# A change to a kernel

A Trainium2 kernel in Tile for eight cores. Each change is traced through the code before it is run; then its result is given, and at the end why.

## The inputs

From the reference program:

~~~python
kernel_name = 'mk_macaron_d2_jaxref_r8_62f761'
~~~

The reference program's inputs, by name, type and shape, before any split over the cores:

~~~text
L0_attn_x: bfloat16 [4, 512, 128]
L0_attn_qkv_w: bfloat16 [3072, 128]
L0_attn_out_w: bfloat16 [128, 1024]
L0_attn_bias_p: bfloat16 [16, 1, 1]
L0_attn_bias_a: bfloat16 [16, 1, 1]
L0_attn_rope_freqs: bfloat16 [32]
L0_ffn_gate_w: bfloat16 [32, 128]
L0_ffn_gate_b: bfloat16 [32]
L0_ffn_w1: bfloat16 [32, 129, 512]
L0_ffn_w2: bfloat16 [32, 513, 128]
L1_attn_Wq: bfloat16 [128, 128]
L1_attn_Wk: bfloat16 [128, 128]
L1_attn_Wv: bfloat16 [128, 128]
L1_attn_Wo: bfloat16 [128, 128]
L1_ffn_w_gate: bfloat16 [352, 128]
L1_ffn_w_up: bfloat16 [352, 128]
L1_ffn_w_down: bfloat16 [128, 352]
~~~

## The kernel

This version passes the check below. Lines that stand in the diff are not repeated here, as marked.

~~~python
import numpy as np
import concourse.bass as bass
from concourse import mybir
BF = mybir.dt.bfloat16
F32 = mybir.dt.float32
FR = mybir.dt.float32r
F16 = mybir.dt.float16
I32 = mybir.dt.int32
A = mybir.AluOpType
AF = mybir.ActivationFunctionType
AX = mybir.AxisListType
G = [list(range(8))]
EPS = 1e-5
MAGIC = 1.5 * 2.0**22
RTIE = 1.0 + 2.0**-21
def input_shard_spec():
    e8 = ("core_a", "core_b", "hbm")
    return {
        "L0_attn_x": (("core_a", "core_b"), None, None),
        "L0_attn_out_w": (None, "hbm"),
        "L0_attn_bias_p": ("hbm", None, None),
        "L0_attn_bias_a": ("hbm", None, None),
        "L0_ffn_w1": (e8, None, None),
        "L0_ffn_w2": (e8, None, None),
        "L1_attn_Wq": (None, "hbm"),
        "L1_attn_Wk": (None, "hbm"),
        "L1_attn_Wv": (None, "hbm"),
        "L1_attn_Wo": ("hbm", None),
    }
def _consts():
    r8 = np.sqrt(np.float64(8.0))
    slopes = np.array([2.0 ** (-0.5 * (i + 1)) for i in range(16)])
    c = np.zeros((128, 260), np.float32)
    c[:, 0:128] = np.eye(128)
    k = np.arange(128)
    c[:, 128:256] = np.where(k[:, None] <= k[None, :], 0.0, -1.0e5)
    c[:, 256] = np.where((k % 64) < 32, -1.0, 1.0)
    for i in range(4):
        c[32 * i + 8, 257], c[32 * i + 8, 258] = 1.0, -255.0
        c[32 * i + 9, 258] = 1.0
    q = np.zeros((2, 128, 4), np.float32)
    for half in range(2):
        for g in range(2):
            for i in range(4):
                s = slopes[half * 8 + g * 4 + i] * r8
                q[half, 32 * i + 8, 2 * g + 1] = s
                q[half, 32 * i + 9, 2 * g] = -s
                q[half, 32 * i + 9, 2 * g + 1] = 255.0 * s
    return c, q
def kernel(tc, ins, outs):
    nc = tc.nc
    out = outs[0]
    V, S, T, P = nc.vector, nc.scalar, nc.tensor, nc.gpsimd
    pid = nc.partition_id()
    half = pid % 2
    bat = pid // 2
# ... lines 57 to 74 stand in the diff
        S.dma_start(out=cst[:], in_=cst_d.ap())
        ident = cst[:, 0:128]
        gwb = ct([32, 128], BF, "gwb")
        nc.sync.dma_start(out=gwb[:], in_=ins["L0_ffn_gate_w"][:, :])
        w1 = ins["L0_ffn_w1"]
        w2 = ins["L0_ffn_w2"]
        w1sb = ct([128, 4, 512], BF, "w1sb")
        nc.sync.dma_start(out=w1sb[:], in_=w1[:, 0:128, :].rearrange("e d j -> d e j"))
        b1sb = ct([1, 4, 512], BF, "b1sb")
        nc.sync.dma_start(out=b1sb[:], in_=w1[:, 128:129, :].rearrange("e o j -> o e j"))
        w2sb = ct([128, 4, 4, 128], BF, "w2sb")
        for e in range(4):
            nc.sync.dma_start(out=w2sb[:, e], in_=w2[e, 0:512, :].rearrange("(c j) o -> j c o", j=128))
        b2sb = ct([1, 4, 128], BF, "b2sb")
        nc.sync.dma_start(out=b2sb[:], in_=w2[:, 512:513, :].rearrange("e o j -> o e j"))
        wqkv = ct([128, 3, 4, 128], BF, "wqkv")
        for j in range(3):
            P.dma_start(
                out=wqkv[:, j],
                in_=ins["L0_attn_qkv_w"][bass.ds(half * 512 + j * 1024, 512), :].rearrange("(t p) d -> p t d", p=128),
# ... lines 95 to 103 stand in the diff
        augq = ct([128, 4], F32, "augq")
        P.dma_start(out=augq[:], in_=aug_d.ap()[bass.ds(half, 1)].rearrange("a p c -> (a p) c"))
        wq1 = ct([128, 2, 64], BF, "wq1")
        nc.sync.dma_start(out=wq1[:, 0, :], in_=ins["L1_attn_Wq"][:, :])
        nc.sync.dma_start(out=wq1[:, 1, :], in_=ins["L1_attn_Wk"][:, :])
        wv1 = ct([128, 64], BF, "wv1")
        nc.sync.dma_start(out=wv1[:], in_=ins["L1_attn_Wv"][:, :])
        wo1b = ct([128, 2, 128], BF, "wo1b")
        P.memset(wo1b[:], 0.0)
        for g in range(2):
            for i in range(4):
                r = (g * 4 + i) * 8
                nc.sync.dma_start(out=wo1b[32 * i : 32 * i + 8, g, :], in_=ins["L1_attn_Wo"][r : r + 8, :])
        wgu = ct([88, 2, 4, 128], BF, "wgu")
        nc.sync.dma_start(out=wgu[:, 0], in_=ins["L1_ffn_w_gate"][:, :].rearrange("(t p) d -> p t d", p=88))
        nc.sync.dma_start(out=wgu[:, 1], in_=ins["L1_ffn_w_up"][:, :].rearrange("(t p) d -> p t d", p=88))
        wdb = ct([128, 352], BF, "wdb")
# ... lines 121 to 128 stand in the diff
        ones8 = ct([1, 8], BF, "ones8")
        P.memset(ones8[:], 1.0)
        x32 = ct([128, 4, 128], F32, "x32")
        V.tensor_copy(x32[:], xb[:])
        def layernorm(x, nt, xn):
            st = wp.tile([128, nt, 6], F32, name="lnst", tag="lnst")
            mv = wp.tile([128, nt, 2], F32, name="lnmv", tag="lnmv")
            for t in range(nt):
                V.bn_stats(st[:, t, :], x[:, t, :])
# ... lines 138 to 145 stand in the diff
            ps = mm_tile("xT")
            for t in range(nt):
                T.transpose(ps[:, t * 128 : t * 128 + 128], xn[:, t, :], ident)
            S.copy(xh, ps[:, 0 : nt * 128])
            V.tensor_tensor(xl, ps[:, 0 : nt * 128], xh, A.subtract)
        def quant(x, nb, np_, dst, floor, tag):
            big = tag == "w"
            am = wp.tile([np_, nb], F32, name="qam", tag=tag + "am")
            V.tensor_reduce(am[:], x, AX.X, A.max, apply_absolute_value=True)
            sc = wp.tile([np_, nb], F32, name="qsc", tag=tag + "sc")
            V.tensor_scalar(sc[:], am[:], 1.0 / 6.0, floor, A.mult, A.max)
            rs = wp.tile([np_, nb], F32, name="qrs", tag=tag + "rs")
            V.tensor_scalar(rs[:], sc[:], RTIE, None, A.mult)
            V.reciprocal(rs[:], rs[:])
            xn = wp.tile([np_, nb, 16], F32, name="qxn", tag="qr0" if big else tag + "xn", bufs=2 if big else 1)
            V.tensor_tensor(xn[:], x, rs[:].unsqueeze(2).to_broadcast([np_, nb, 16]), A.mult)
            c = wp.tile([np_, nb, 16], F32, name="qc", tag="qr1" if big else tag + "c", bufs=2 if big else 1)
            V.tensor_scalar(c[:].bitcast(I32), xn[:].bitcast(I32), 0x7F800000, None, A.bitwise_and)
            V.tensor_scalar(c[:], c[:], 1.0, MAGIC, A.max, A.mult)
            V.tensor_tensor(xn[:], xn[:], c[:], A.add)
            V.tensor_tensor(xn[:], xn[:], c[:], A.subtract)
# ... lines 167 to 173 stand in the diff
            lg = mm_tile("lg")
            T.matmul(lg[0:32, :], gwT[:], xh, start=True, stop=False)
            T.matmul(lg[0:32, :], gwT[:], xl, start=False, stop=True)
            v8 = wp.tile([32, 8], F32, name="v8", tag="v8")
            V.max(v8[:], lg[0:32, :])
            nm = wp.tile([32, 1], F32, name="nm", tag="nm")
            V.tensor_scalar(nm[:], v8[:, 0:1], -1.0, None, A.mult)
            ex = wp.tile([32, 512], F32, name="ex", tag="ex")
            sm = wp.tile([32, 1], F32, name="sm", tag="sm")
            S.activation(ex[:], lg[0:32, :], AF.Exp, bias=nm[:, 0:1], accum_out=sm[:])
            mk = wp.tile([32, 512], F32, name="mk", tag="mk")
            V.tensor_scalar(mk[:], lg[0:32, :], v8[:, 7:8], None, A.is_ge)
            rs = wp.tile([32, 1], F32, name="mrs", tag="mrs")
            V.reciprocal(rs[:], sm[:])
            M = wp.tile([32, 512], F32, name="M", tag="M")
            V.scalar_tensor_tensor(M[:], ex[:], rs[:, 0:1], mk[:], A.mult, A.mult)
            mt = mm_tile("mt")
            for t in range(4):
                T.transpose(mt[:, t * 32 : t * 32 + 32], M[:, t * 128 : t * 128 + 128], ident[0:32, 0:32])
            MT = wp.tile([128, 4, 32], F32, name="MT", tag="MT")
            V.tensor_copy(MT[:].rearrange("p t e -> p (t e)"), mt[:, 0:128])
            mg = mm_tile("mg")
            for t in range(4):
                T.matmul(mg[:, 0:32], xn[:, t, :], MT[:, t, :], start=(t == 0), stop=(t == 3))
            ms = wp.tile([128, 8, 4], F32, name="ms", tag="ms")
            V.tensor_copy(ms[:].rearrange("p a b -> p (a b)"), mg[:, 0:32])
            mr = wp.tile([128, 8, 4], F32, name="mr", tag="mr")
            with tc.collective(replica_groups=G, shared_outs=[mr[:]], sems=1) as cc:
                inc = cc.remote_dma_broadcast_einops(mr[:], ms[:], remote_sem=cc.sems[0], rearrange="R P S F -> S P R F")
                cc.wait_inc(cc.sems[0], inc, acquire=[mr[:]])
            mhl = wp.tile([128, 4, 2, 8], F16, name="mhl", tag="mhl")
            mre = mr[:].rearrange("p r e -> p e r")
            V.tensor_copy(mhl[:, :, 0, :], mre)
            V.tensor_tensor(mhl[:, :, 1, :], mre, mhl[:, :, 0, :], A.subtract)
            hp = mm_tile("hp")
            for ec in range(16):
                T.matmul(
                    hp[:, ec * 16 : ec * 16 + 16], b1sb[:, ec // 4, (ec % 4) * 128 : (ec % 4) * 128 + 128], onesz[:],
                    start=(ec == 0), stop=False, skip_group_check=True,
                )
            for ec in range(16):
                e, c = ec // 4, ec % 4
                T.matmul(
                    hp[:, ec * 16 : ec * 16 + 16], w1sb[:, e, c * 128 : c * 128 + 128],
                    mhl[:, e].rearrange("p a b -> p (a b)"), start=False, stop=(ec == 15), skip_group_check=True,
                )
            hs = wp.tile([128, 16, 8], F32, name="hs", tag="hs")
# ... lines 221 to 226 stand in the diff
            op = mm_tile("op")
            T.matmul(op[0:8, :], ones8[:], b2sb[:].rearrange("o e d -> o (e d)"), start=True, stop=False, skip_group_check=True)
            for e in range(4):
                for c in range(4):
                    for l in range(2):
                        T.matmul(
                            op[0:8, e * 128 : e * 128 + 128], hh[:, l, e * 4 + c, :], w2sb[:, e, c, :],
                            start=False, stop=(e == 3 and c == 3 and l == 1), skip_group_check=True,
                        )
            osb = wp.tile([8, 512], F32, name="osb", tag="osb")
            V.tensor_copy(osb[:], op[0:8, :])
            oall = wp.tile([32, 128], F32, name="oall", tag="oall")
            with tc.collective(replica_groups=G, shared_outs=[oall[:]], sems=1) as cc:
                inc = cc.remote_dma_broadcast_einops(
                    oall[:], osb[:], remote_sem=cc.sems[0], rearrange="R S (e d) -> S (R e) d", sizes={"e": 4}
# ... lines 242 to 276 stand in the diff
        V.tensor_copy(frq[:], frb[:])
        ang = wp.tile([128, 512], F32, name="ang", tag="ta", bufs=2)
        V.tensor_scalar(ang[:], pos[:], frq[:, 0:1], None, A.mult)
        nn = wp.tile([128, 512], F32, name="nn", tag="tb", bufs=2)
        V.tensor_scalar(nn[:], ang[:], float(1 / (2 * np.pi)), 1.5 * 2.0**23, A.mult, A.add)
        V.tensor_scalar(nn[:], nn[:], 1.5 * 2.0**23, None, A.subtract)
        C1 = 6.28125
        C2 = float(2 * np.pi - C1)
        V.scalar_tensor_tensor(ang[:], nn[:], -C1, ang[:], A.mult, A.add)
        V.scalar_tensor_tensor(ang[:], nn[:], -C2, ang[:], A.mult, A.add)
        V.tensor_scalar(nn[:], ang[:], float(np.pi / 2), float(-2 * np.pi), A.is_gt, A.mult)
        V.scalar_tensor_tensor(nn[:], ang[:], float(np.pi / 2), nn[:], A.add, A.add)
        PI = 3.1415925
        V.tensor_scalar(ang[:], ang[:], PI, -PI, A.min, A.max)
        V.tensor_scalar(nn[:], nn[:], PI, -PI, A.min, A.max)
        cosT = ct([128, 512], F32, "cosT")
        sinT = ct([128, 512], F32, "sinT")
# ... lines 294 to 323 stand in the diff
            T.matmul(vp[:], xl[:, t * 128 : t * 128 + 128], wT[:, 2, :], start=False, stop=True)
            vv = vp[:].rearrange("p (h f) -> p h f", f=64)
# ... lines 326 to 386 stand in the diff
        M, oall = moe(xn, xh[:], xl[:], 1)
        xo = ct([128, 2, 128], F32, "xo")
        V.tensor_copy(xo[:], x32[:, bass.ds(half * 2, 2), :])
        Mo = ct([32, 256], F32, "Mo")
        V.tensor_copy(Mo[:], M[:, bass.ds(half * 256, 256)])
        yp = mm_tile("yp2")
        for t in range(2):
            T.matmul(yp[:, t * 128 : t * 128 + 128], Mo[:, t * 128 : t * 128 + 128], oall[:], start=True, stop=True)
        xof = xo[:].rearrange("p t d -> p (t d)")
        V.scalar_tensor_tensor(xof, yp[:, 0:256], 0.5, xof, A.mult, A.add)
        wguT = ct([128, 2, 352], F32, "wguT")
        for j in range(2):
            wf = wp.tile([88, 4, 128], F32, name="wf", tag="ta", bufs=2)
            P.tensor_copy(wf[:], wgu[:, j])
            wqz = wp.tile([88, 4, 128], F32, name="wqz", tag="tb", bufs=2)
            quant(wf[:].rearrange("p t (b s) -> p (t b) s", s=16), 32, 88, wqz[:].rearrange("p t (b s) -> p (t b) s", s=16), 1e-12, "w")
            ps = mm_tile("wgp")
            for t in range(4):
                T.transpose(ps[:, t * 88 : t * 88 + 88], wqz[:, t, :], ident[0:88, 0:88])
            S.copy(wguT[:, j, :], ps[:, 0:352])
        wdf = ct([128, 352], F32, "wdf")
        P.tensor_copy(wdf[:], wdb[:])
        wdq = ct([128, 352], F32, "wdq")
        quant(wdf[:].rearrange("p (b s) -> p b s", s=16), 22, 128, wdq[:].rearrange("p (b s) -> p b s", s=16), 1e-12, "h")
        wdT = ct([128, 3, 128], F32, "wdT")
        KI = (128, 128, 96)
        ps = mm_tile("wdp")
        for t in range(3):
            T.transpose(ps[0 : KI[t], t * 128 : t * 128 + 128], wdq[:, t * 128 : t * 128 + KI[t]], ident)
        S.copy(wdT[:, 0:2, :].rearrange("p a b -> p (a b)"), ps[:, 0:256])
        S.copy(wdT[0:96, 2, :], ps[0:96, 256:384])
        xno = ct([128, 2, 128], F32, "xno")
        def ffn():
            layernorm(xo, 2, xno)
            xq = wp.tile([128, 2, 128], F32, name="xq", tag="xq")
            quant(xno[:].rearrange("p t (b s) -> p (t b) s", s=16), 16, 128, xq[:].rearrange("p t (b s) -> p (t b) s", s=16), 1e-12, "x")
            xp = mm_tile("xqT")
            for t in range(2):
# ... lines 425 to 431 stand in the diff
                    T.matmul(gu[:, j, 0:352], xqT[:, t * 128 : t * 128 + 128], wguT[:, j, :], start=True, stop=True)
                th = wp.tile([128, 352], F32, name="th", tag="th")
                S.activation(th[:], gu[:, 0, 0:352], AF.Tanh, scale=0.5)
                h = wp.tile([128, 352], F32, name="h", tag="h")
                V.scalar_tensor_tensor(h[:], th[:], 1.0, gu[:, 0, 0:352], A.add, A.mult)
                V.tensor_tensor(h[:], h[:], gu[:, 1, 0:352], A.mult)
                hq = wp.tile([128, 352], F32, name="hq", tag="hq")
                quant(h[:].rearrange("p (b s) -> p b s", s=16), 22, 128, hq[:].rearrange("p (b s) -> p b s", s=16), 2e-12, "h")
                hp = mm_tile("hqT")
                for i in range(3):
                    T.transpose(hp[0 : KI[i], i * 128 : i * 128 + 128], hq[:, i * 128 : i * 128 + KI[i]], ident)
                hqT = wp.tile([128, 3, 128], F32, name="hqTs", tag="hqTs")
                S.copy(hqT[:, 0:2, :].rearrange("p a b -> p (a b)"), hp[:, 0:256])
                S.copy(hqT[0:96, 2, :], hp[0:96, 256:384])
                for i in range(3):
                    T.matmul(
                        yp[:, t * 128 : t * 128 + 128], hqT[0 : KI[i], i, :], wdT[0 : KI[i], i, :], start=(i == 0), stop=(i == 2)
                    )
                V.scalar_tensor_tensor(xo[:, t, :], yp[:, t * 128 : t * 128 + 128], 0.25, xo[:, t, :], A.mult, A.add)
        ffn()
        wqp = ct([128, 2, 2, 128], BF, "wqp")
        P.memset(wqp[:], 0.0)
        for j in range(2):
            for g in range(2):
                P.tensor_copy(
                    wqp[:, j, g, :].rearrange("p (i f) -> p i f", f=32)[:, :, 0:8],
                    wq1[:, j, g * 32 : g * 32 + 32].rearrange("p (i f) -> p i f", f=8),
                )
        wo1 = ct([128, 2, 128], F32, "wo1")
        P.tensor_copy(wo1[:], wo1b[:])
        agk = ct([128, 512], F32, "agk")
        V.tensor_scalar(agk[:], pos[:], cst[:, 257:258], cst[:, 258:259], A.mult, A.add)
        agq = ct([128, 2, 512], F32, "agq")
        for g in range(2):
            V.tensor_scalar(agq[:, g, :], pos[:], augq[:, 2 * g : 2 * g + 1], augq[:, 2 * g + 1 : 2 * g + 2], A.mult, A.add)
        V1 = ct([128, 4, 8, 32], F32, "V1")
# ... lines 468 to 473 stand in the diff
        xall = wp.tile([128, 8, 512], F16, name="xall", tag="every")
        with tc.collective(replica_groups=G, shared_outs=[xall[:]], sems=1) as cc:
            inc = cc.remote_dma_broadcast_einops(
                xall[:], xhl[:].rearrange("p l f -> p (l f)"), remote_sem=cc.sems[0], repeat="R p f -> S p R f"
            )
            cc.wait_inc(cc.sems[0], inc, acquire=[xall[:]])
        for a in range(2):
            sl = xall[:, bass.ds(bat * 2 + a, 1), :].rearrange("p a f -> p (a f)")
            V.tensor_copy(xh[:, a * 256 : a * 256 + 256], sl[:, 0:256])
            V.tensor_copy(xl[:, a * 256 : a * 256 + 256], sl[:, 256:512])
        vp = mm_tile("v1p")
        for t in range(4):
            T.matmul(vp[:, t * 64 : t * 64 + 64], xh[:, t * 128 : t * 128 + 128], wv1[:], start=True, stop=False)
            T.matmul(vp[:, t * 64 : t * 64 + 64], xl[:, t * 128 : t * 128 + 128], wv1[:], start=False, stop=True)
        S.copy(
            V1[:, :, :, 0:8].rearrange("p t h f -> p (t h) f"),
            vp[:, 0:256].rearrange("p (th f) -> p th f", f=8),
        )
        zp = mm_tile("z1")
        zsb = wp.tile([128, 512], F32, name="zsb", tag="ysb")
        yT = wp.tile([128, 2, 512], F32, name="yT", tag="vl8")
        qk1 = wp.tile([128, 2, 2, 512], F32, name="qk1", tag="big8")
        for g in range(2):
            for j in range(2):
                pq = mm_tile("q1")
                T.matmul(pq[:], wqp[:, j, g, :], xh[:], start=True, stop=False)
# ... lines 500 to 507 stand in the diff
                    sc = ps_sc.tile([128, 2, 512], F32, name="sc1", tag="sc")
                    for i2 in range(2):
                        i = hp_ * 2 + i2
                        T.matmul(
                            sc[:, i2, q0:512], qk1[32 * i : 32 * i + 32, g, 1, q0 : q0 + 128],
                            qk1[32 * i : 32 * i + 32, g, 0, q0:512], start=True, stop=True, tile_position=(32 * i, 0),
                        )
                    V.tensor_tensor(
# ... lines 516 to 522 stand in the diff
                        T.matmul(
                            ao[32 * i : 32 * i + 32, q0:512], V1[:, kt, g * 4 + i, :], p1[:, i2, q0:512],
                            start=(kt == 0), stop=(kt == 3), tile_position=(0, 32 * i), skip_group_check=True,
                        )
                        T.matmul(
                            as_[32 * i : 32 * i + 32, q0:512], ones32[:], p1[:, i2, q0:512],
# ... lines 529 to 536 stand in the diff
        V.tensor_copy(zsb[:], zp[:])
        def add_own(every):
            ev = every[:].rearrange("p r (t d) -> p (r t) d", d=128)
            for a in range(2):
                V.tensor_tensor(xo[:], xo[:], ev[:, bass.ds(bat * 8 + 4 * a + half * 2, 2), :], A.add)
        pair_sum(zsb[:], add_own)
        ffn()
        ob = ct([128, 256], BF, "ob")
        V.tensor_copy(ob[:], xof)
        oall_ = wp.tile([128, 8, 256], BF, name="oall_", tag="every")
        with tc.collective(replica_groups=G, shared_outs=[oall_[:]], sems=1) as cc:
            inc = cc.remote_dma_broadcast_einops(oall_[:], ob[:], remote_sem=cc.sems[0], repeat="R p f -> S p R f")
            cc.wait_inc(cc.sems[0], inc, acquire=[oall_[:]])
        for b in range(4):
            eng = nc.sync if b % 2 == 0 else nc.scalar
            eng.dma_start(
                out=out[b].rearrange("(t p) d -> p t d", p=128),
                in_=oall_[:, 2 * b : 2 * b + 2, :].rearrange("p a (t d) -> p (a t) d", d=128),
            )
~~~

## The check

Each version is built for the chip and then run in the instruction-level simulator with its race detector on. The run must end, and the outputs must be finite and agree with the reference within bounds. A version can fail by a data race, a semaphore race, a deadlock, NaN or inf, wrong values, a read of memory that it has not written, or a refusal by the build. The simulator fills memory that was never written with NaN and refuses most reads of bytes that still belong to an earlier tile. Tile gives a tile its slot at its first write; tiles of one tag take their slots in the order in which the code first writes them, while other ready work may be reordered; a deadlock over slots is found when the kernel is built.

## Change 1, to the kernel above

~~~diff
--- before.py
+++ after.py
@@ -57,18 +57,28 @@
     cnp, qnp = _consts()
     cst_d = nc.inline_tensor(cnp, name="cst_main")
     aug_d = nc.inline_tensor(qnp, name="cst_aug")
-    f_d = nc.dram_tensor("toep_scratch", [8, 1024], F32)
     import contextlib
     with contextlib.ExitStack() as es:
         cp = es.enter_context(tc.sbuf_pool(name="const", bufs=1))
         wp = es.enter_context(tc.sbuf_pool(name="work", bufs=1))
         ps_sc = es.enter_context(tc.psum_pool(name="ps_sc", bufs=2))
         ps_acc = es.enter_context(tc.psum_pool(name="ps_acc", bufs=1))
-        ps_mm = es.enter_context(tc.psum_pool(name="ps_mm", bufs=2))
+        ps_mm = es.enter_context(tc.psum_pool(name="ps_mm", bufs=1))
         def ct(shape, dt, name):
             return cp.tile(shape, dt, name=name)
-        def mm_tile(name="mm"):
-            return ps_mm.tile([128, 512], F32, name=name, tag="mm")
+        mmc = [0]
+        def mm_tile(name="mm", dt=F32, slot=None):
+            if slot is None:
+                slot = mmc[0] % 2
+                mmc[0] += 1
+            return ps_mm.tile([128, 512 if dt == F32 else 1024], dt, name=name, tag="mm%d" % slot)
+        def act_tables(set_id, ap):
+            S.add_instruction(
+                mybir.InstLoadActFuncSet(
+                    act_func_set_id=set_id, name=nc.get_next_instruction_name(),
+                    ins=[S.lower_ap(ap)], outs=[S.lower_ap(ap)],
+                )
+            )
         xb = ct([128, 4, 128], BF, "xb")
         nc.sync.dma_start(out=xb[:], in_=ins["L0_attn_x"][0].rearrange("(t p) d -> p t d", p=128))
         cst = ct([128, 260], F32, "cst")
@@ -95,9 +105,10 @@
             )
         owb = ct([128, 4, 128], BF, "owb")
         nc.sync.dma_start(out=owb[:], in_=ins["L0_attn_out_w"][:, :].rearrange("d (t f) -> d t f", f=128))
-        pa = ct([8, 2], BF, "pa")
-        S.dma_start(out=pa[:, 0:1], in_=ins["L0_attn_bias_p"][:, :, 0])
-        S.dma_start(out=pa[:, 1:2], in_=ins["L0_attn_bias_a"][:, :, 0])
+        pa = ct([128, 2, 8], BF, "pa")
+        for j, nm_ in enumerate(("L0_attn_bias_p", "L0_attn_bias_a")):
+            src = ins[nm_][:, 0, 0]
+            S.dma_start(out=pa[:, j, :], in_=bass.AP(tensor=src.tensor, offset=src.offset, ap=[[0, 128], [1, 8]]))
         frb = ct([128, 1], BF, "frb")
         for i in range(4):
             S.dma_start(out=frb[32 * i : 32 * i + 32, :], in_=ins["L0_attn_rope_freqs"][:].unsqueeze(1))
@@ -121,8 +132,8 @@
         nc.sync.dma_start(out=wdb[:], in_=ins["L1_ffn_w_down"][:, :])
         identb = ct([128, 128], BF, "identb")
         P.tensor_copy(identb[:], ident)
-        mhalf = ct([128, 4], F32, "mhalf")
-        P.memset(mhalf[:], -0.5)
+        epsc = ct([128, 1], F32, "epsc")
+        V.memset(epsc[:], EPS)
         onesz = ct([1, 16], BF, "onesz")
         P.memset(onesz[:], 0.0)
         P.memset(onesz[:, 0:8], 1.0)
@@ -138,8 +149,8 @@
             for t in range(nt):
                 V.bn_aggr(mv[:, t, :], st[:, t, :])
             rs = wp.tile([128, nt], F32, name="lnrs", tag="lnrs")
-            V.tensor_scalar(rs[:], mv[:, :, 1], EPS, None, A.add)
-            P.tensor_tensor(rs[:], rs[:], mhalf[:, 0:nt], A.pow)
+            S.activation(rs[:], mv[:, :, 1], AF.Ln, bias=epsc[:, 0:1])
+            S.activation(rs[:], rs[:], AF.Exp, scale=-0.5)
             for t in range(nt):
                 V.tensor_scalar(xn[:, t, :], x[:, t, :], mv[:, t, 0:1], rs[:, t : t + 1], A.subtract, A.mult)
         def transpose_split(xn, nt, xh, xl):
@@ -167,7 +178,7 @@
             V.tensor_tensor(dst, xn[:], sc[:].unsqueeze(2).to_broadcast([np_, nb, 16]), A.mult)
         gwT = ct([128, 32], BF, "gwT")
         def prep_gate():
-            ps = ps_mm.tile([128, 1024], BF, name="gwps", tag="mm")
+            ps = mm_tile("gwps", BF)
             T.transpose(ps[:, 0:32], gwb[:], identb[0:32, 0:32])
             V.tensor_copy(gwT[:], ps[:, 0:32])
         def moe(xn, xh, xl, idx):
@@ -221,6 +232,7 @@
             V.tensor_reduce(hs[:], hp[:, 0:256].rearrange("p (a l r) -> p a r l", l=2, r=8), AX.X, A.add)
             hg = wp.tile([128, 16, 8], F32, name="hg", tag="hg")
             S.activation(hg[:], hs[:], AF.Gelu)
+            act_tables(6, hg[0:1, 0, 0:1])
             hh = wp.tile([128, 2, 16, 8], F16, name="hh", tag="hh")
             V.tensor_copy(hh[:, 0], hg[:])
             V.tensor_tensor(hh[:, 1], hg[:], hh[:, 0], A.subtract)
@@ -242,35 +254,6 @@
                 )
                 cc.wait_inc(cc.sems[0], inc, acquire=[oall[:]])
             return M, oall
-        prep_gate()
-        xn = ct([128, 4, 128], F32, "xn")
-        xh = ct([128, 512], F16, "xh")
-        xl = ct([128, 512], F16, "xl")
-        layernorm(x32, 4, xn)
-        transpose_split(xn, 4, xh[:], xl[:])
-        M, oall = moe(xn, xh[:], xl[:], 0)
-        yp = mm_tile("yp")
-        for t in range(4):
-            T.matmul(yp[:, t * 128 : t * 128 + 128], M[:, t * 128 : t * 128 + 128], oall[:], start=True, stop=True)
-        xf = x32[:].rearrange("p t d -> p (t d)")
-        V.scalar_tensor_tensor(xf, yp[:], 0.5, xf, A.mult, A.add)
-        wT = ct([128, 3, 512], BF, "wT")
-        wR = ct([128, 2, 512], BF, "wR")
-        for j in range(3):
-            ps = ps_mm.tile([128, 1024], BF, name="wtp", tag="mm")
-            for t in range(4):
-                T.transpose(ps[:, t * 128 : t * 128 + 128], wqkv[:, j, t, :], identb[:])
-            S.copy(wT[:, j, :], ps[:, 0:512])
-            if j < 2:
-                src = ps[:, 0:512].rearrange("p (h two f) -> p h two f", two=2, f=32)
-                dst = wR[:, j, :].rearrange("p (h two f) -> p h two f", two=2, f=32)
-                S.copy(dst[:, :, 0, :], src[:, :, 1, :])
-                S.copy(dst[:, :, 1, :], src[:, :, 0, :])
-        owT = ct([128, 4, 128], F32, "owT")
-        ps = ps_mm.tile([128, 1024], BF, name="owp", tag="mm")
-        for t in range(4):
-            T.transpose(ps[:, t * 128 : t * 128 + 128], owb[:, t, :], identb[:])
-        S.copy(owT[:].rearrange("p t d -> p (t d)"), ps[:, 0:512])
         pos = ct([128, 512], F32, "pos")
         P.iota(pos[:], [[1, 512]], base=0, channel_multiplier=0, allow_small_or_imprecise_dtypes=True)
         frq = ct([128, 1], F32, "frq")
@@ -294,30 +277,72 @@
         S.activation(cosT[:], nn[:], AF.Sin)
         S.activation(sinT[:], ang[:], AF.Sin)
         V.tensor_scalar(sinT[:], sinT[:], cst[:, 256:257], None, A.mult)
-        pac = ct([8, 2], F32, "pac")
-        V.tensor_scalar(pac[:], pa[:], 0.01, None, A.max)
-        V.tensor_scalar(pac[:, 0:1], pac[:, 0:1], -1.0, None, A.mult)
-        dist = wp.tile([8, 1024], F32, name="dist", tag="ee", bufs=2)
-        P.iota(dist[:], [[1, 1024]], base=-511, channel_multiplier=0, allow_small_or_imprecise_dtypes=True)
-        V.scalar_tensor_tensor(dist[:], dist[:], -1.0, dist[:], A.mult, A.max)
-        V.tensor_scalar(dist[:], dist[:], pac[:, 1:2], 1.0, A.mult, A.add)
-        P.tensor_tensor(dist[:], dist[:], pac[:, 0:1].to_broadcast([8, 1024]), A.pow)
-        P.dma_start(out=f_d.ap(), in_=dist[:])
-        Et = ct([128, 8, 896], F32, "Et")
-        for h in range(8):
-            fa = f_d.ap()
-            nc.sync.dma_start(
-                out=Et[:, h, :], in_=bass.AP(tensor=fa.tensor, offset=h * 1024, ap=[[1, 128], [1, 896]])
-            )
+        act_tables(6, sinT[0:1, 0:1])
+        prep_gate()
+        xn = ct([128, 4, 128], F32, "xn")
+        xh = ct([128, 512], F16, "xh")
+        xl = ct([128, 512], F16, "xl")
         layernorm(x32, 4, xn)
         transpose_split(xn, 4, xh[:], xl[:])
+        M, oall = moe(xn, xh[:], xl[:], 0)
+        yp = mm_tile("yp")
+        for t in range(4):
+            T.matmul(yp[:, t * 128 : t * 128 + 128], M[:, t * 128 : t * 128 + 128], oall[:], start=True, stop=True)
+        xf = x32[:].rearrange("p t d -> p (t d)")
+        V.scalar_tensor_tensor(xf, yp[:], 0.5, xf, A.mult, A.add)
+        wT = ct([128, 3, 512], BF, "wT")
+        wR = ct([128, 2, 512], BF, "wR")
+        for j in range(3):
+            ps = mm_tile("wtp", BF)
+            for t in range(4):
+                T.transpose(ps[:, t * 128 : t * 128 + 128], wqkv[:, j, t, :], identb[:])
+            S.copy(wT[:, j, :], ps[:, 0:512])
+            if j < 2:
+                src = ps[:, 0:512].rearrange("p (h two f) -> p h two f", two=2, f=32)
+                dst = wR[:, j, :].rearrange("p (h two f) -> p h two f", two=2, f=32)
+                S.copy(dst[:, :, 0, :], src[:, :, 1, :])
+                S.copy(dst[:, :, 1, :], src[:, :, 0, :])
+        owT = ct([128, 4, 128], F32, "owT")
+        ps = mm_tile("owp", BF)
+        for t in range(4):
+            T.transpose(ps[:, t * 128 : t * 128 + 128], owb[:, t, :], identb[:])
+        S.copy(owT[:].rearrange("p t d -> p (t d)"), ps[:, 0:512])
+        pac = ct([128, 2, 8], F32, "pac")
+        V.tensor_scalar(pac[:], pa[:], 0.01, None, A.max)
+        V.tensor_scalar(pac[:, 0, :], pac[:, 0, :], -8.0, None, A.mult)
+        dist = wp.tile([128, 896], F32, name="dist", tag="ee", bufs=4)
+        P.iota(dist[:], [[1, 896]], base=-384, channel_multiplier=-1, allow_small_or_imprecise_dtypes=True)
+        S.activation(dist[:], dist[:], AF.Abs)
+        Lt = ct([128, 8, 896], F32, "Lt")
+        for h in range(8):
+            S.activation(Lt[:, h, :], dist[:], AF.Ln, scale=pac[:, 1, h : h + 1], bias=1.0)
+            V.tensor_scalar(Lt[:, h, :], Lt[:, h, :], pac[:, 0, h : h + 1], None, A.mult)
         VH = ct([128, 4, 8, 128], FR, "VH")
+        onesf = ct([128, 128], F32, "onesf")
+        P.memset(onesf[:], 1.0)
+        for t in range(4):
+            P.tensor_copy(VH[:, t, :, 64:128], onesf[:, 0:64].unsqueeze(1).to_broadcast([128, 8, 64]))
+        gs = ct([128, 2], F32, "gs")
+        for j in range(2):
+            gp = mm_tile("gram")
+            for t in range(4):
+                w_ = wT[:, j, t * 128 : t * 128 + 128]
+                T.matmul(gp[:, t * 128 : t * 128 + 128], w_, w_, start=True, stop=True)
+            gj = wp.tile([128, 512], F32, name="gj", tag="ta", bufs=2)
+            S.activation(gj[:], gp[:], AF.Square, accum_out=gs[:, j : j + 1])
+        gp = mm_tile("gram")
+        T.matmul(gp[:, 0:2], onesf[:], gs[:], start=True, stop=True)
+        g2 = ct([128, 2], F32, "g2")
+        V.tensor_copy(g2[:], gp[:, 0:2])
+        uns = ct([128, 1], F32, "uns")
+        V.tensor_scalar(uns[:], g2[:, 0:1], g2[:, 1:2], float(60.0**4 / 2.0**16), A.mult, A.is_ge)
+        unsi = ct([128, 1], I32, "unsi")
+        V.tensor_copy(unsi[:], uns[:])
+        safe8 = ct([128, 1], F32, "safe8")
+        V.tensor_scalar(safe8[:], uns[:], -0.125, 0.125, A.mult, A.add)
+        layernorm(x32, 4, xn)
+        transpose_split(xn, 4, xh[:], xl[:])
         VL = wp.tile([128, 4, 8, 64], FR, name="VL", tag="vl8")
-        onesf = ct([128, 64], F32, "onesf")
-        P.memset(onesf[:], 1.0)
-        for kt in range(4):
-            for h in range(8):
-                P.tensor_copy(VH[:, kt, h, 64:128], onesf[:])
         for t in range(4):
             vp = mm_tile("vp")
             T.matmul(vp[:], xh[:, t * 128 : t * 128 + 128], wT[:, 2, :], start=True, stop=False)
@@ -326,61 +351,88 @@
             S.copy(VH[:, t, :, 0:64], vv)
             V.tensor_tensor(VL[:, t], vv, VH[:, t, :, 0:64].bitcast(F32), A.subtract)
         oT = wp.tile([128, 4, 512], F32, name="oT", tag="big8")
-        for pr in range(4):
+        def project(pr):
             rot = []
             for j in range(2):
-                pa_ = mm_tile("qa")
-                T.matmul(pa_[:], wT[:, j, pr * 128 : pr * 128 + 128], xh[:], start=True, stop=True)
-                pb_ = mm_tile("qb")
-                T.matmul(pb_[:], wR[:, j, pr * 128 : pr * 128 + 128], xh[:], start=True, stop=True)
-                ta = wp.tile([128, 512], F32, name="ta", tag="ta", bufs=2)
-                tb = wp.tile([128, 512], F32, name="tb", tag="tb", bufs=2)
-                V.tensor_tensor(ta[:], pa_[:], cosT[:], A.mult)
-                V.tensor_tensor(tb[:], pb_[:], sinT[:], A.mult)
+                tt = []
+                for w_, tab in ((wT, cosT), (wR, sinT)):
+                    p_ = mm_tile("qa", slot=0)
+                    T.matmul(p_[:], w_[:, j, pr * 128 : pr * 128 + 128], xh[:], start=True, stop=True)
+                    t_ = wp.tile([128, 512], F32, name="ta", tag="ta", bufs=2)
+                    V.tensor_tensor(t_[:], p_[:], tab[:], A.mult)
+                    tt.append(t_)
                 qr = wp.tile([128, 512], FR, name="qr%d" % j, tag="qr%d" % j, bufs=2)
-                P.tensor_tensor(qr[:], ta[:], tb[:], A.add)
+                P.tensor_tensor(qr[:], tt[0][:], tt[1][:], A.add)
                 rot.append(qr)
-            q_, k_ = rot
-            acc = [ps_acc.tile([128, 512], F32, name="acc%d" % i, tag="acc%d" % i) for i in range(2)]
-            for kt in range(4):
-                sc = ps_sc.tile([128, 2, 512], F32, name="sc", tag="sc")
+            return rot
+        def attn0(true_max):
+            yp = mm_tile("yo", slot=1)
+            rot = project(0)
+            for pr in range(4):
+                q_, k_ = rot
+                if true_max:
+                    mrow = wp.tile([1, 2, 512], F32, name="mrow", tag="mrow")
+                    mcol = wp.tile([128, 2, 4], F32, name="mcol", tag="mcol")
+                    for i in range(2):
+                        for t in range(4):
+                            sc = ps_sc.tile([128, 2, 512], F32, name="scm", tag="sc")
+                            T.matmul(
+                                sc[:, 0, :], q_[64 * i : 64 * i + 64, t * 128 : t * 128 + 128], k_[64 * i : 64 * i + 64, :],
+                                start=True, stop=True, tile_position=(64 * i, 0),
+                            )
+                            zz = wp.tile([128, 2, 512], F32, name="zm", tag="ee", bufs=4)
+                            V.tensor_tensor(zz[:, 0, :], sc[:, 0, :], Lt[:, 2 * pr + i, 384 - 128 * t : 896 - 128 * t], A.add)
+                            V.tensor_reduce(mcol[:, i, t : t + 1], zz[:, 0, :], AX.X, A.max, negate=True)
+                            mp = mm_tile("mp", slot=0)
+                            T.transpose(mp[0:1, 0:128], mcol[:, i, t : t + 1], ident)
+                            V.tensor_copy(mrow[:, i, t * 128 : t * 128 + 128], mp[0:1, 0:128])
+                acc = ps_acc.tile([128, 2, 512], F32, name="acc", tag="acc")
+                for kt in range(4):
+                    sc = ps_sc.tile([128, 2, 512], F32, name="sc", tag="sc")
+                    for i in range(2):
+                        T.matmul(
+                            sc[:, i, :], k_[64 * i : 64 * i + 64, kt * 128 : kt * 128 + 128], q_[64 * i : 64 * i + 64, :],
+                            start=True, stop=not true_max, tile_position=(64 * i, 0), skip_group_check=true_max,
+                        )
+                        if true_max:
+                            T.matmul(sc[:, i, :], onesf[0:1, :], mrow[:, i, :], start=False, stop=True, skip_group_check=True)
+                    zz = wp.tile([128, 2, 512], F32, name="zz", tag="ee", bufs=4)
+                    (P if kt == 1 else V).tensor_tensor(
+                        zz[:], sc[:], Lt[:, 2 * pr : 2 * pr + 2, 384 - 128 * kt : 896 - 128 * kt], A.add
+                    )
+                    pt = wp.tile([128, 2, 512], FR, name="pt", tag="pt", bufs=4)
+                    S.activation(pt[:], zz[:], AF.Exp, scale=0.125 if true_max else safe8[:, 0:1])
+                    if kt == 1 and pr < 3:
+                        rot = project(pr + 1)
+                    for i in range(2):
+                        h = 2 * pr + i
+                        T.matmul(acc[:, i, :], VH[:, kt, h, :], pt[:, i, :], start=(kt == 0), stop=False, skip_group_check=True)
+                        T.matmul(acc[0:64, i, :], VL[:, kt, h, :], pt[:, i, :], start=False, stop=(kt == 3), skip_group_check=True)
+                rc = wp.tile([64, 2, 512], F32, name="rc", tag="rc", bufs=2)
+                S.activation(rc[:], acc[64:128], AF.Ln)
+                S.activation(rc[:], rc[:], AF.Exp, scale=-1.0)
                 for i in range(2):
+                    V.tensor_tensor(oT[64 * i : 64 * i + 64, pr, :], acc[0:64, i, :], rc[:, i, :], A.mult)
+                for t in range(4):
                     T.matmul(
-                        sc[:, i, :], k_[64 * i : 64 * i + 64, kt * 128 : kt * 128 + 128], q_[64 * i : 64 * i + 64, :],
-                        start=True, stop=True, tile_position=(64 * i, 0),
+                        yp[:, t * 128 : t * 128 + 128], oT[:, pr, t * 128 : t * 128 + 128], owT[:, pr, :],
+                        start=(pr == 0 and t == 0), stop=(pr == 3), skip_group_check=True,
                     )
-                ee = wp.tile([128, 2, 512], F32, name="ee", tag="ee", bufs=2)
-                S.activation(ee[:], sc[:], AF.Exp, scale=0.125)
-                pt = wp.tile([128, 2, 512], FR, name="pt", tag="pt", bufs=2)
-                eb = Et[:, 2 * pr : 2 * pr + 2, 128 * kt : 128 * kt + 512]
-                er = bass.AP(tensor=eb.tensor, offset=eb.offset + 511, ap=[list(eb.ap[0]), list(eb.ap[1]), [-1, 512]])
-                V.tensor_tensor(pt[:], ee[:], er, A.mult)
-                for i in range(2):
-                    h = 2 * pr + i
-                    T.matmul(acc[i][:], VH[:, kt, h, :], pt[:, i, :], start=(kt == 0), stop=False, skip_group_check=True)
-                    T.matmul(acc[i][0:64, :], VL[:, kt, h, :], pt[:, i, :], start=False, stop=(kt == 3), skip_group_check=True)
-            for i in range(2):
-                rc = wp.tile([64, 512], F32, name="rc", tag="rc", bufs=2)
-                V.reciprocal(rc[:], acc[i][64:128, :])
-                V.tensor_tensor(oT[64 * i : 64 * i + 64, pr, :], acc[i][0:64, :], rc[:], A.mult)
+            V.tensor_copy(ysb[:], yp[:])
+        ysb = wp.tile([128, 512], F32, name="ysb", tag="ysb")
+        attn0(False)
+        flag = nc.values_load(unsi[0:1, 0:1], min_val=0, max_val=1)
+        with tc.If(flag > 0):
+            attn0(True)
+        def add_full(every):
+            V.tensor_tensor(xf, xf, every[:, bass.ds(bat * 2, 1), :].rearrange("p a f -> p (a f)"), A.add)
+            V.tensor_tensor(xf, xf, every[:, bass.ds(bat * 2 + 1, 1), :].rearrange("p a f -> p (a f)"), A.add)
         def pair_sum(parts, dst_fn):
             every = wp.tile([128, 8, 512], F32, name="every", tag="every")
             with tc.collective(replica_groups=G, shared_outs=[every[:]], sems=1) as cc:
                 inc = cc.remote_dma_broadcast_einops(every[:], parts, remote_sem=cc.sems[0], repeat="R p f -> S p R f")
                 cc.wait_inc(cc.sems[0], inc, acquire=[every[:]])
             dst_fn(every)
-        yp = mm_tile("yo")
-        for t in range(4):
-            for pr in range(4):
-                T.matmul(
-                    yp[:, t * 128 : t * 128 + 128], oT[:, pr, t * 128 : t * 128 + 128], owT[:, pr, :],
-                    start=(pr == 0), stop=(pr == 3),
-                )
-        ysb = wp.tile([128, 512], F32, name="ysb", tag="ysb")
-        V.tensor_copy(ysb[:], yp[:])
-        def add_full(every):
-            V.tensor_tensor(xf, xf, every[:, bass.ds(bat * 2, 1), :].rearrange("p a f -> p (a f)"), A.add)
-            V.tensor_tensor(xf, xf, every[:, bass.ds(bat * 2 + 1, 1), :].rearrange("p a f -> p (a f)"), A.add)
         pair_sum(ysb[:], add_full)
         layernorm(x32, 4, xn)
         transpose_split(xn, 4, xh[:], xl[:])
@@ -425,7 +477,7 @@
                 T.transpose(xp[:, t * 128 : t * 128 + 128], xq[:, t, :], ident)
             xqT = wp.tile([128, 256], F32, name="xqTs", tag="xqTs")
             S.copy(xqT[:], xp[:, 0:256])
-            yp = ps_acc.tile([128, 512], F32, name="ffy", tag="acc0")
+            yp = ps_acc.tile([128, 2, 512], F32, name="ffy", tag="acc")[:, 0, :]
             for t in range(2):
                 gu = ps_sc.tile([128, 2, 512], F32, name="gu", tag="sc")
                 for j in range(2):
@@ -468,6 +520,7 @@
         P.memset(V1[:], 0.0)
         ones32 = ct([128, 32], F32, "ones32")
         P.memset(ones32[:], 1.0)
+        act_tables(6, xo[0:1, 0, 0:1])
         layernorm(xo, 2, xno)
         xhl = ct([128, 2, 256], F16, "xhl")
         transpose_split(xno, 2, xhl[:, 0, :], xhl[:, 1, :])
@@ -500,8 +553,8 @@
                 T.matmul(pq[:], wqp[:, j, g, :], xl[:], start=False, stop=True)
                 V.tensor_tensor(qk1[:, g, j, :], pq[:], agq[:, g, :] if j == 0 else agk[:], A.add)
         for g in range(2):
-            ao = ps_acc.tile([128, 512], F32, name="ao", tag="acc0")
-            as_ = ps_acc.tile([128, 512], F32, name="as", tag="acc1")
+            aa = ps_acc.tile([128, 2, 512], F32, name="aa", tag="acc")
+            ao, as_ = aa[:, 0, :], aa[:, 1, :]
             for kt in range(4):
                 q0 = kt * 128
                 for hp_ in range(2):
@@ -516,7 +569,7 @@
                         sc[:, :, q0 : q0 + 128], sc[:, :, q0 : q0 + 128],
                         cst[:, 128:256].unsqueeze(1).to_broadcast([128, 2, 128]), A.add,
                     )
-                    p1 = wp.tile([128, 2, 512], F32, name="p1", tag="ee", bufs=2)
+                    p1 = wp.tile([128, 2, 512], F32, name="p1", tag="ee", bufs=4)
                     S.activation(p1[:, :, q0:512], sc[:, :, q0:512], AF.Exp, scale=float(1 / np.sqrt(8.0)))
                     for i2 in range(2):
                         i = hp_ * 2 + i2
@@ -529,8 +582,9 @@
                             start=(kt == 0), stop=(kt == 3), tile_position=(0, 32 * i), skip_group_check=True,
                         )
             rc = wp.tile([128, 512], F32, name="rc1", tag="rc1")
-            V.reciprocal(rc[:], as_[:])
-            V.tensor_tensor(yT[:, g, :], ao[:], rc[:], A.mult)
+            S.activation(rc[:], as_, AF.Ln)
+            S.activation(rc[:], rc[:], AF.Exp, scale=-1.0)
+            V.tensor_tensor(yT[:, g, :], ao, rc[:], A.mult)
         for t in range(4):
             for g in range(2):
                 T.matmul(zp[:, t * 128 : t * 128 + 128], yT[:, g, t * 128 : t * 128 + 128], wo1[:, g, :], start=(g == 0), stop=(g == 1))
~~~

### Trace

**Step 1. The hunks, in order.**
- Pools: `f_d` goes. `ps_mm` has bufs=1 and tags `mm0`/`mm1`, picked by a counter or by `slot=`. `act_tables` adds an activation-table load on ScalarE.
- `pa` becomes [128, 2, 8] through a step-0 DMA.
- `mhalf` gives way to `epsc`. In layernorm, Ln and Exp on ScalarE replace the Pool power.
- `gwps` goes through `mm_tile`. A table load follows Gelu.
- Layer 0 moves below the sin/cos tables.
- `Et` (exponentiated bias in DRAM scratch) becomes `Lt` (log bias). A gram test sets `unsi` and `safe8`.
- Attention becomes `project` and `attn0(true_max)`, with `acc` as one two-bank tile, `ee` and `pt` at 4 buffers, and a conditional second pass.
- `ffy`, `ao` and `as_` become views of the `acc` tag.
- `p1` gets bufs=4. The L1 reciprocal becomes Ln and Exp.

**Step 2. PSUM banks.** `sc` is [128, 2, 512] F32, which is 4096 bytes or two banks, and two buffers take four. `acc` takes two banks with one buffer. `mm0` and `mm1` take one bank each, the BF form being 1024 × 2 = 2048 bytes. The sum is 4 + 2 + 2 = 8 banks of eight, so PSUM fits exactly.

**Step 3. Do the `mm` slots deadlock?** `yp = mm_tile("yo", slot=1)` is first written after `pr` = 0 finishes its four `kt` trips, and is held until `V.tensor_copy(ysb[:], yp[:])`. Inside that span, `project` asks only for `slot=0`, and `mp` also asks for `slot=0`. At `pr` = 0, `kt` = 1, `project(1)` makes four tiles in `mm0`, each freed by its `V.tensor_tensor(t_[:], p_[:], tab[:], A.mult)`. At `pr` = 3 the guard `pr < 3` stops projection. No holder of `mm1` needs another `mm1`. For `zp = mm_tile("z1")`, the four `q1` tiles come after it in counter order, but its first write is the matmul with `yT` at the end, so it holds no slot while they pass. No cycle appears.

**Step 4. The rotating SBUF slots.** `rot` keeps one q and one k while `project(pr + 1)` makes another pair. `qr0` and `qr1` have two buffers each, so pair 0 in use and pair 1 pending fit. Pair 2 is made at `pr` = 1, `kt` = 1; it needs pair 0's slots, whose last readers are the score matmuls at `pr` = 0, `kt` = 3. Those are earlier in the code and do not wait for pair 2. `ta` has two buffers and both are released by the Pool add before the next `j`. This holds.

**Step 5. The Pool operands in attention.** The score tile is `sc = ps_sc.tile([128, 2, 512], F32, name="sc", tag="sc")`, from `ps_sc`, opened by `tc.psum_pool(name="ps_sc", bufs=2)`. It must be PSUM, since `T.matmul(sc[:, i, :], ...)` writes it. The next line is

`(P if kt == 1 else V).tensor_tensor(zz[:], sc[:], Lt[...], A.add)`

with `P = nc.gpsimd` from the head of the kernel. By hand, at `pr` = 0: `kt` = 0 picks V, with one PSUM input and one SBUF input, which is legal for VectorE. `kt` = 1 picks P, so GpSimd is given `sc[:]`, a PSUM operand, as its first input. `kt` = 2 and `kt` = 3 pick V again. The same happens at `pr` = 1, 2 and 3.

Could the operand really lie in SBUF? No: no copy of `sc` stands between the matmul and the add. Could engine choice be rerouted? The line names `nc.gpsimd` and not `nc.any`, so the engine is fixed. The Trainium skill's page "PSUM — Partial Sum Buffer" gives GpSimdE neither read nor write access to PSUM and states that a GpSimd op with a PSUM operand fails the back end's verifier. The condition is a Python value at build time, so the instruction is always emitted, even in the unconditional `attn0(False)`.

**Step 6. Other Pool work added.** `P.tensor_copy(VH[:, t, :, 64:128], onesf[...])` reads and writes SBUF. `P.tensor_tensor(qr[:], tt[0][:], tt[1][:], A.add)` takes `wp` tiles, which are SBUF. `P.iota(dist[:], ...)` writes SBUF. The illegal operand is confined to the `kt == 1` line.

**Step 7. The bias values.** `dist[p, x] = x - 384 - p`, then Abs. For key tile `kt` the slice starts at 384 − 128·kt, so column q gives |q − 128·kt − p|, the distance from query q to key 128·kt + p. At `kt` = 0 the range is 384 to 896, at `kt` = 3 it is 0 to 512; both are inside 896. `Lt` is −8·p·ln(1 + a·d), and scale 0.125 turns that into the log of the old factor. The bias agrees with the old product.

**Step 8. Softmax guard and tables.** `uns` is 1 or 0, and `safe8` is 0 or 0.125, so the first pass stays finite when the gram bound is exceeded. Denominators are sums of exponentials, which suits Ln then Exp(−x). `act_tables(6, ...)` depends on the set numbering, which the Trainium skill does not say. On a chip a function missing from the active set would give wrong values, but the skill's ScalarE page says that this is normally prevented, since a load is put before every activation that needs one.

**Step 9. Accumulation.** `acc[:, i, :]` for `i` = 0 and 1 lies in separate banks, each with its own `start=(kt == 0)`. For `yp` in `attn0`, only `pr == 0 and t == 0` starts: the bank's bits are cleared once, the other three column blocks overwrite on first touch, and later `pr` add. This is a sound form for shared banks. In L1, `ao` and `as_` are separate banks of `aa`.

**Step 10. Space.** `ee` and `pt` each gain two 4096-byte buffers, `rc` gains 4096 bytes and `mrow` adds 4096. The total is not formed here. An overflow would be a build refusal too.

**Step 11. Weighing.** The Pool read of `sc` at `kt == 1` is certain on every schedule and is found while building, before any value or race in the simulator counts. The table-set number and the SBUF total are only possible faults. The forecast is a refusal by the build over a GpSimd instruction with a PSUM operand.

Verdict before the run: the build refuses it (chance of passing: 3 in 100).

### Result

The version was refused by the build.

~~~text
ValueError: I-529 (InstTensorTensor): ins[0], tensor 'sc_525', is in PSUM, which the Pool engine (nc.gpsimd) cannot read or write, and the compiler refuses it. Issue this instruction on nc.vector or nc.scalar, or give it a tensor in SBUF
~~~

## Trying a fix

Step 5 of the trace found this fault: tensor 'sc_525' of the message is the score tile `sc` from `ps_sc`, and instruction I-529, an InstTensorTensor with it as ins[0], is the add that `(P if kt == 1 else V)` sends to `nc.gpsimd`. VectorE already does the other three adds.

~~~diff
--- before.py
+++ after.py
@@ -398,5 +398,5 @@
                             T.matmul(sc[:, i, :], onesf[0:1, :], mrow[:, i, :], start=False, stop=True, skip_group_check=True)
                     zz = wp.tile([128, 2, 512], F32, name="zz", tag="ee", bufs=4)
-                    (P if kt == 1 else V).tensor_tensor(
+                    V.tensor_tensor(
                         zz[:], sc[:], Lt[:, 2 * pr : 2 * pr + 2, 384 - 128 * kt : 896 - 128 * kt], A.add
                     )
~~~

With the add on `V` for every `kt`, one input is in PSUM and `Lt` is in SBUF, which VectorE accepts, and no other printed Pool instruction names a PSUM tile. The operands, values and slots stay as they were. The refusal may have hidden others: the SBUF total with four `ee` and four `pt` buffers, the table set number 6, or the slots around the conditional `attn0(True)`. These leave real doubt. Chance of passing: 66 in 100.

The patched version was refused by the build.

~~~text
ValueError: Not enough space for pool "work" with 120.40625 kb per partition, max_allocated=0 in MemoryType.SB. There was 97.125 kb per partition left
Pool allocated at kernel.py:63
~~~

### A second try, on top of the first

The first fault is gone: `sc` is no longer given to Pool, and the SBUF shortage it hid now shows. Pool "work" asks for 120.40625 kb with 97.125 kb left, so 23.28125 kb must go. Step 10 left this total open. The change added two 4 kb buffers to `ee` and two to `pt` (16 kb), doubled each of two `rc` buffers from 2 to 4 kb (4 kb), and added `mrow`, whose 4 kb are reserved on every partition: 24 kb. Taken from this growth alone, the repair must return nearly all of it. `ee` and `pt` go back to two buffers and `rc` to one, which saves 20 kb. `mrow` shares tag `rc`, since its last reader is a score matmul at `kt` = 3, before `rc` is first written, and it is next written after `rc` was read.

~~~diff
--- before.py
+++ after.py
@@ -311,5 +311,5 @@
         V.tensor_scalar(pac[:], pa[:], 0.01, None, A.max)
         V.tensor_scalar(pac[:, 0, :], pac[:, 0, :], -8.0, None, A.mult)
-        dist = wp.tile([128, 896], F32, name="dist", tag="ee", bufs=4)
+        dist = wp.tile([128, 896], F32, name="dist", tag="ee", bufs=2)
         P.iota(dist[:], [[1, 896]], base=-384, channel_multiplier=-1, allow_small_or_imprecise_dtypes=True)
         S.activation(dist[:], dist[:], AF.Abs)
@@ -372,5 +372,5 @@
                 q_, k_ = rot
                 if true_max:
-                    mrow = wp.tile([1, 2, 512], F32, name="mrow", tag="mrow")
+                    mrow = wp.tile([1, 2, 512], F32, name="mrow", tag="rc", bufs=1)
                     mcol = wp.tile([128, 2, 4], F32, name="mcol", tag="mcol")
                     for i in range(2):
@@ -381,5 +381,5 @@
                                 start=True, stop=True, tile_position=(64 * i, 0),
                             )
-                            zz = wp.tile([128, 2, 512], F32, name="zm", tag="ee", bufs=4)
+                            zz = wp.tile([128, 2, 512], F32, name="zm", tag="ee", bufs=2)
                             V.tensor_tensor(zz[:, 0, :], sc[:, 0, :], Lt[:, 2 * pr + i, 384 - 128 * t : 896 - 128 * t], A.add)
                             V.tensor_reduce(mcol[:, i, t : t + 1], zz[:, 0, :], AX.X, A.max, negate=True)
@@ -397,9 +397,9 @@
                         if true_max:
                             T.matmul(sc[:, i, :], onesf[0:1, :], mrow[:, i, :], start=False, stop=True, skip_group_check=True)
-                    zz = wp.tile([128, 2, 512], F32, name="zz", tag="ee", bufs=4)
+                    zz = wp.tile([128, 2, 512], F32, name="zz", tag="ee", bufs=2)
                     V.tensor_tensor(
                         zz[:], sc[:], Lt[:, 2 * pr : 2 * pr + 2, 384 - 128 * kt : 896 - 128 * kt], A.add
                     )
-                    pt = wp.tile([128, 2, 512], FR, name="pt", tag="pt", bufs=4)
+                    pt = wp.tile([128, 2, 512], FR, name="pt", tag="pt", bufs=2)
                     S.activation(pt[:], zz[:], AF.Exp, scale=0.125 if true_max else safe8[:, 0:1])
                     if kt == 1 and pr < 3:
@@ -409,5 +409,5 @@
                         T.matmul(acc[:, i, :], VH[:, kt, h, :], pt[:, i, :], start=(kt == 0), stop=False, skip_group_check=True)
                         T.matmul(acc[0:64, i, :], VL[:, kt, h, :], pt[:, i, :], start=False, stop=(kt == 3), skip_group_check=True)
-                rc = wp.tile([64, 2, 512], F32, name="rc", tag="rc", bufs=2)
+                rc = wp.tile([64, 2, 512], F32, name="rc", tag="rc", bufs=1)
                 S.activation(rc[:], acc[64:128], AF.Ln)
                 S.activation(rc[:], rc[:], AF.Exp, scale=-1.0)
@@ -570,5 +570,5 @@
                         cst[:, 128:256].unsqueeze(1).to_broadcast([128, 2, 128]), A.add,
                     )
-                    p1 = wp.tile([128, 2, 512], F32, name="p1", tag="ee", bufs=4)
+                    p1 = wp.tile([128, 2, 512], F32, name="p1", tag="ee", bufs=2)
                     S.activation(p1[:, :, q0:512], sc[:, :, q0:512], AF.Exp, scale=float(1 / np.sqrt(8.0)))
                     for i2 in range(2):
~~~

The savings are 8 kb in `ee`, 8 in `pt`, 4 in `rc` and 4 in `mrow`, so the pool needs 96.40625 kb of the 97.125 kb left. Each reused slot waits only for readers earlier in the code, so the smaller counts should bring no cycle. What remains is what the refusals may still hide: the table loads with set 6, the conditional second pass and the values from Ln and Exp. Chance of passing: 70 in 100.

The patched version passed the check.

The run confirms both repairs for the check: VectorE alone adds the bias, and `work` fits. It does not show whether `attn0(True)` ran, and the patched version was not run on a chip. The patch cures both faults. It gives up Pool's share at `kt == 1`, the third and fourth `ee` and `pt` buffers and the second `rc` buffer. The seven space edits ran only together, but by the numbers of the message none of the four savings can be left out: without even a 4 kb one the pool would need 100.40625 kb, above the 97.125 kb left.

## Why change 1 failed

Engine rule: the Trainium skill's page "PSUM — Partial Sum Buffer" gives GpSimd neither a read nor a write of PSUM. Before the change the scores had no Pool reader: ScalarE took them with `S.activation(ee[:], sc[:], AF.Exp, scale=0.125)`, and VectorE multiplied the result.

Space rule: a pool takes, for each tag, its buffer count times its largest tile per partition, and a tile on one partition is reserved at full width on all of them. Before the change `ee` and `pt` had two buffers each, `rc` was half as wide, and there was no `mrow`. That kept the `work` pool about 24 kb smaller.

On a chip. The build refuses this version, so no program exists and nothing reaches a chip.

The trace in hindsight. Step 5 decided the first refusal, by following `sc` to its pool and `P` to its engine. Step 10 named the second fault: its terms, two 4096-byte buffers each for `ee` and `pt`, 4096 bytes for `rc` and 4096 for `mrow`, sum to 24 kb. The build gave the total that the trace did not form. Step 2's eight PSUM banks (4 + 2 + 2) and step 7's `Lt` slices, 384 to 896 and 0 to 512, recount the same.

Step 1 placed `Et` in DRAM scratch. It was an SBUF tile in the `const` pool, filled from the scratch `f_d`; this did not bear on the verdict. Step 11 called the SBUF total only a possible fault. It was a certain one, hidden because the build stopped at the Pool operand first. Step 8's table-set doubt brought no failure: the patched version keeps every `act_tables(6, ...)` line and passed. That does not test the branch under `tc.If(flag > 0)` unless the inputs raised the flag.

To carry over. When a change hands some loop trips of an elementwise instruction to `nc.gpsimd`, follow each operand to its pool, since GpSimd can neither read nor write PSUM. When it also raises buffer counts, widens tiles or adds tags, add up the growth per partition: the first refusal can hide a pool that no longer fits.
